# Fixed order for all sync-queue DMAs, one-DMA score exchange, and a new interleaving and PSUM bank rotation for the two Strassen-Winograd layers

A Trainium2 kernel in Tile, reviewed for correctness before it was run.

## The reference

~~~python
import numpy as np
import jax
import jax.numpy as jnp
def _softmax(x, axis=-1):
    return jax.nn.softmax(x, axis=axis)
def _gelu(x):
    return jax.nn.gelu(x, approximate=True)
def _silu(x):
    return jax.nn.silu(x)
def _sigmoid(x):
    return jax.nn.sigmoid(x)
def _layernorm(x, axis=-1, eps=1e-5):
    m = jnp.mean(x, axis=axis, keepdims=True)
    v = jnp.var(x, axis=axis, keepdims=True)
    return (x - m) / jnp.sqrt(v + eps)
def _scatter_add(tgt, idx, src, axis=0):
    return tgt.at[idx].add(src)
def _segment_sum(src, seg, n):
    return jax.ops.segment_sum(src, seg, n)
kernel_name = 'mk_adj_resnorm_d2_adj_512_bfedf4'
def setup_inputs(seed: int = 0):
    np.random.seed(seed)
    _w = jnp.asarray
    def _rec_inputs():
        import jax
        import jax.numpy as jnp
        _gk = jax.random.key(seed)
        x = -0.0003929 + 0.9999 * jax.random.normal(jax.random.fold_in(_gk, 1), (64, 256, 512), jnp.float32)
        _a = jax.random.bernoulli(jax.random.fold_in(_gk, 2), 0.125, (64, 256, 256))
        _a = jnp.logical_or(_a, jnp.swapaxes(_a, -1, -2))
        _a = jnp.logical_or(_a, jnp.eye(256, dtype=bool))
        _af = _a.astype(jnp.float32)
        _af = _af * jax.random.uniform(jax.random.fold_in(_gk, 3), (64, 256, 256), jnp.float32, 0.05, 1)
        adj = _af
        _nm = jnp.ones((64, 256), dtype=bool)
        nodemask = jnp.where(_nm, 1.0, 0.0).astype(jnp.float32)
        return x, adj, nodemask
    x, adj, nodemask = _rec_inputs()
    def _L0_gnn_setup():
        import jax, jax.numpy as jnp
        import numpy as np
        EPS = 1e-06
        key = jax.random.key(seed)
        k1, k2, k3 = jax.random.split(key, 3)
        B, N, F, O = (8, 4096, 512, 512)
        x = jax.random.normal(k1, (B, N, F), dtype=jnp.float32)
        adj = jax.random.uniform(k2, (B, N, N), dtype=jnp.float32)
        W = jax.random.normal(k3, (O, 2 * F), dtype=jnp.float32) * (1.0 / np.sqrt(2 * F))
        return {'x': x, 'adj': adj, 'W': W}
    _L0_gnn_all = _L0_gnn_setup()
    _L0_gnn_in = {k: v for k, v in _L0_gnn_all.items() if k in ('W', )}
    del _L0_gnn_all
    def _L1_gnn_setup():
        import jax, jax.numpy as jnp
        import numpy as np
        B, N, IN_DIM, ATT_DIM = (2, 8192, 512, 512)
        key = jax.random.key(seed)
        k1, k2, k3, k4 = jax.random.split(key, 4)
        X = jax.random.normal(k1, (B, N, IN_DIM), dtype=jnp.float32)
        adj = jax.random.uniform(k2, (B, N, N), dtype=jnp.float32)
        mask = jnp.ones((B, N), dtype=jnp.float32)
        Wqk = jax.random.normal(k3, (IN_DIM, 2 * ATT_DIM), dtype=jnp.float32) / np.sqrt(IN_DIM)
        Wv = jax.random.normal(k4, (IN_DIM, IN_DIM), dtype=jnp.float32) / np.sqrt(IN_DIM)
        return {'X': X, 'adj': adj, 'mask': mask, 'Wqk': Wqk, 'Wv': Wv}
    _L1_gnn_all = _L1_gnn_setup()
    _L1_gnn_in = {k: v for k, v in _L1_gnn_all.items() if k in ('Wqk', 'Wv', )}
    del _L1_gnn_all
    return {
        "x": x,
        "adj": adj,
        "nodemask": nodemask,
        "L0_gnn_W": _L0_gnn_in["W"],
        "L1_gnn_Wqk": _L1_gnn_in["Wqk"],
        "L1_gnn_Wv": _L1_gnn_in["Wv"],
    }
def reference(x, adj, nodemask, L0_gnn_W, L1_gnn_Wqk, L1_gnn_Wv):
    import jax
    import jax.numpy as jnp
    def _L0_gnn_ref(x, adj, W):
        import jax, jax.numpy as jnp
        import numpy as np
        EPS = 1e-06
        deg = jnp.sum(adj, axis=-1, keepdims=True)
        agg = jnp.einsum('bij,bjf->bif', adj, x) / jnp.maximum(deg, EPS)
        cat = jnp.concatenate([x, agg], axis=2)
        out = jnp.einsum('bnf,of->bno', cat, W)
        return jax.nn.relu(out)
    def _L1_gnn_ref(X, adj, mask, Wqk, Wv):
        import jax, jax.numpy as jnp
        import numpy as np
        B, N, IN_DIM, ATT_DIM = (2, 8192, 512, 512)
        qk = X @ Wqk
        q, k = jnp.split(qk, 2, axis=-1)
        v = X @ Wv
        att_dim = q.shape[-1]
        inv_scale = 1.0 / jnp.sqrt(jnp.float32(att_dim))
        k_m = k * mask[:, :, None]
        agg = jnp.einsum('bij,bjd->bid', adj, k_m)
        w = inv_scale * mask * jnp.einsum('bid,bid->bi', q, agg)
        L = jax.nn.softmax(w, axis=1)[:, :, None] * v
        return L
    x = _layernorm(x + _L0_gnn_ref(x, adj, L0_gnn_W), axis=-1)
    x = _layernorm(x + _L1_gnn_ref(x, adj, nodemask, L1_gnn_Wqk, L1_gnn_Wv), axis=-1)
    return x
~~~

## The kernel before

This version passed the check below.

~~~python
from collections import deque
from contextlib import ExitStack
import concourse.bass as bass
import concourse.tile as tile
from concourse import mybir
from concourse._compat import with_exitstack
from concourse.masks import make_identity
F32 = mybir.dt.float32
BF16 = mybir.dt.bfloat16
AF = mybir.ActivationFunctionType
OP = mybir.AluOpType
AX = mybir.AxisListType
P = 128
Q = 32
DEG_EPS = 1e-6
LN_EPS = 1e-5
A11, A21, A12, A22 = ((u, v) for u in range(2) for v in range(2))
S1, S2, S3, S4 = range(4)
class Side:
    def __init__(self, pool, name):
        self.pool, self.name = pool, name
        self.a = pool.tile([P, 2, 2, 2, 2, P], F32, name=name)
        self.s = self.i = None
    def open_sums(self):
        self.s = self.pool.tile([P, 2, 4, 2, P], F32, name=self.name + "_s")
        self.i = self.pool.tile([P, 4, 3, P], F32, name=self.name + "_i")
    def block(self, s, ks):
        return self.s[:, ks, s] if isinstance(s, int) else self.a[:, ks, s[0], :, s[1]]
    def chunk(self, s, k, e):
        return self.s[:, k, s, e] if isinstance(s, int) else self.a[:, k, s[0], e, s[1]]
    def first_row(self, k, e):
        return self.a[:, k, :, e, 0]
@with_exitstack
def resnorm_kernel(
    ctx: ExitStack,
    tc: tile.TileContext,
    x: bass.AP,
    x_t: bass.AP,
    adj: bass.AP,
    adj_t: bass.AP,
    mask_t: bass.AP,
    w_t: bass.AP,
    wqk_t: bass.AP,
    wv: bass.AP,
    out: bass.AP,
):
    nc = tc.nc
    B, N, F = x.shape
    A = wqk_t.shape[0] // 2
    NT, NF, NA = N // P, F // P, A // P
    H, HF = NF // 2, F // 2
    NP = B // 2
    assert NT == 2 and NF == 4 and B % 2 == 0
    inv_scale = 1.0 / float(A) ** 0.5
    nc.scalar.preload_act_table_set("natural_log_exp_and_others")
    const = ctx.enter_context(tc.tile_pool(name="const", bufs=1))
    pool = ctx.enter_context(tc.tile_pool(name="pool", bufs=1))
    small = ctx.enter_context(tc.tile_pool(name="small", bufs=4))
    psum = ctx.enter_context(tc.tile_pool(name="psum", bufs=1, space=bass.MemoryType.PSUM))
    dram = ctx.enter_context(tc.tile_pool(name="dram", bufs=2, space=bass.MemoryType.DRAM))
    banks = [[psum.tile([P, F], F32, name=f"bank{2 * n + k}") for k in range(2)] for n in range(4)]
    (adjs, rows, xs, Xs, rdegs, sumsA, sumsM, owns, ys, zs, aggs, vs, x1Ts, scores, columns, rows_d, rows_w,
     probs) = ({} for _ in range(18))
    late_work, spare = deque(), [0.0]
    def tick(us):
        spare[0] = min(spare[0] + us, 1.5)
        while late_work and spare[0] > 0.0:
            cost, work = late_work.popleft()
            spare[0] -= cost
            work()
    def flush():
        while late_work:
            late_work.popleft()[1]()
    def soon(us=0.7):
        spare[0] -= us
    def run(order, **units):
        for name in order.split():
            units[name].pop(0)()
    vector, placed = [None], [None]
    def mm(ps, a, b, start=False):
        i = nc.tensor.matmul(ps, a, b, start=start, stop=True, skip_group_check=True)
        tc.keep_in_program_order(i)
    def first(out, in_):
        return tc.keep_in_program_order(nc.sync.dma_start(out, in_))
    dma = [first]
    def load_adj(j):
        adjs[j] = pool.tile([P, 2, NT, N], F32, name="adj", bufs=2)
        for k in range(2):
            dma[0](adjs[j][:, k], adj_t[2 * j + k].rearrange("(t p) i -> p t i", p=P))
    def load_rows(j):
        rows[j] = pool.tile([P, 2 * NT * F], F32, name="turn")[:, :2 * NT * N].rearrange(
            "p (k t n) -> p k t n", k=2, t=NT)
        for k in range(2):
            dma[0](rows[j][:, k], adj[2 * j + k].rearrange("(t p) j -> p t j", p=P))
    def load_x(j):
        xs[j] = pool.tile([P, 2, NT, F], F32, name="x")
        for k in range(2):
            dma[0](xs[j][:, k], x[2 * j + k].rearrange("(t p) f -> p t f", p=P))
    def load_xT(j):
        Xs[j] = Side(pool, "xT")
        for k in range(2):
            dma[0](Xs[j].a[:, k].rearrange("p h e t n -> p (h e) (t n)"),
                   x_t[2 * j + k].rearrange("(c p) n -> p c n", p=P))
    w0 = const.tile([P, 2 * NF, F], F32, name="w0")
    w1 = const.tile([P, 2 * NF, F], F32, name="w1")
    setup = ExitStack()
    sp = setup.enter_context(tc.tile_pool(name="setup", bufs=1))
    wqk = sp.tile([P, 2 * NA, F], F32, name="wqk")
    for a in range(NA):
        src = wqk_t.rearrange("(h a p) f -> a p h f", p=P, h=2)[a]
        first(wqk.rearrange("p (h a) f -> a p h f", h=2)[a], src)
    w0_of = w_t.rearrange("(k h p) o -> k p h o", p=P, h=H)
    for k in (0, 2):
        first(w0[:, k * H:(k + 1) * H, :], w0_of[k])
    load_xT(0)
    for k in (3, 1):
        first(w0[:, k * H:(k + 1) * H, :], w0_of[k])
    load_adj(0)
    load_rows(0)
    load_x(0)
    mask_sb = const.tile([P, B, NT], F32, name="mask_sb")
    first(mask_sb, mask_t)
    first(w1[:, NF:, :], wv.rearrange("(c p) o -> p c o", p=P))
    dma[0] = nc.sync.dma_start
    ident = const.tile([P, P], F32, name="ident")
    make_identity(nc, ident)
    eps = const.tile([P, 1], F32, name="eps")
    nc.vector.memset(eps, LN_EPS)
    wide = [const.tile([P, Q], F32, name=f"wide{k}") for k in (0, 1)]
    for w in wide:
        nc.vector.memset(w, 0.0)
    ones = const.tile([1, P], BF16, name="ones")
    nc.vector.memset(ones, 1.0)
    def fill(pair):
        for k in range(2):
            mm(pair[k].rearrange("p (a n) -> p a n", n=P), ones,
               ones[:, None, :].to_broadcast([1, F // P, P]), start=True)
    for pair in banks:
        fill(pair)
    def weight_product(c, ps):
        def unit(a):
            def go():
                mm(ps, wqk[:, a, c * P:(c + 1) * P], wqk[:, NA + a, :], start=(a == 0))
                if a == NA - 1:
                    nc.scalar.copy(w1[:, c, :], ps)
                tick(0.85)
            return go
        return [unit(a) for a in range(NA)]
    def weight_sums(w, name):
        b11, b21, b12, b22 = (w[:, k * H:(k + 1) * H, :] for k in range(4))
        t1, t2, t4 = (const.tile([P, H, F], F32, name=f"{name}{k}") for k in (1, 2, 4))
        it = const.tile([P, 3, 3, HF], F32, name=f"{name}i")
        sides = {"B22": b22, "T2": t2, "T3": b12, "T4": t4}
        nc.vector.tensor_sub(t1, b12, b11)
        nc.vector.tensor_sub(t2, b22, t1)
        nc.vector.tensor_sub(b12, b22, b12)
        nc.vector.tensor_sub(t4, b21, t2)
        both = w[:, :NF, :].rearrange("p (h e) f -> p h e f", h=2)
        for b, k in ((both, slice(0, 2)), (t1[:, None], slice(2, 3))):
            c11, c12, c21, c22 = (b[:, :, e, h * HF:(h + 1) * HF] for e in range(2) for h in range(2))
            i1, i2, i4 = (it[:, r, k] for r in range(3))
            nc.vector.tensor_sub(i1, c12, c11)
            nc.vector.tensor_sub(i2, c22, i1)
            nc.vector.tensor_sub(c12, c22, c12)
            nc.vector.tensor_sub(i4, c21, i2)
        for n, (p, b) in enumerate((("P1", b11), ("P2", b21), ("P5", t1))):
            sides[p] = {"B11": b[:, 0, :HF], "B21": b[:, 1, :HF], "B22": b[:, 1, HF:], "T3": b[:, 0, HF:],
                        "T1": it[:, 0, n], "T2": it[:, 1, n], "T4": it[:, 2, n]}
        return sides
    def outer_sums(X, eng, ks=slice(0, 2)):
        if X.s is None:
            X.open_sums()
        a = lambda s: X.block(s, ks)
        eng.tensor_add(a(S1), a(A21), a(A22))
        eng.tensor_sub(a(S2), a(S1), a(A11))
        eng.tensor_sub(a(S3), a(A11), a(A21))
        eng.tensor_sub(a(S4), a(A12), a(S2))
    def inner_sums(X, eng):
        for ks, b in ((slice(0, 2), X.first_row), (slice(2, 3), lambda k, e: X.s[:, k, S1:S1 + 1, e])):
            a11, a12, a21, a22 = (b(k, e) for k in range(2) for e in range(2))
            i = [X.i[:, r, ks] for r in range(4)]
            eng.tensor_add(i[0], a21, a22)
            eng.tensor_sub(i[1], i[0], a11)
            eng.tensor_sub(i[2], a11, a21)
            eng.tensor_sub(i[3], a12, i[1])
    def adj_sums(j):
        a, s = adjs[j], pool.tile([P, 4, 2, P], F32, name="sa", bufs=2)
        a11, a21, a12, a22 = (a[:, :, t, h * P:(h + 1) * P] for t in range(2) for h in range(2))
        nc.gpsimd.tensor_add(s[:, 0], a21, a22)
        nc.gpsimd.tensor_sub(s[:, 1], s[:, 0], a11)
        nc.gpsimd.tensor_sub(s[:, 2], a11, a21)
        nc.gpsimd.tensor_sub(s[:, 3], a12, s[:, 1])
        return {"A11": a11, "A12": a12, "A22": a22, "S1": s[:, 0], "S2": s[:, 1], "S3": s[:, 2], "S4": s[:, 3]}
    def mask_adj(j):
        for k in range(2):
            for t in range(NT):
                nc.scalar.activation(adjs[j][:, k, t], adjs[j][:, k, t], AF.Copy,
                                     scale=mask_sb[:, 2 * j + k, t:t + 1])
    def degrees(j):
        deg = small.tile([P, 2, NT], F32, name="deg")
        r = rows.pop(j)
        for k in range(2):
            for t in range(NT):
                nc.scalar.activation(r[:, k, t], r[:, k, t], AF.Copy, accum_out=deg[:, k, t:t + 1])
        rdegs[j] = small.tile([P, 2, NT], F32, name="rdeg")
        nc.vector.tensor_scalar(rdegs[j], deg, DEG_EPS, None, op0=OP.max)
        nc.vector.reciprocal(rdegs[j], rdegs[j])
    def inner(p, X, sides, w, q, done=lambda fifth: None):
        n, block = {"P1": (0, A11), "P2": (1, A12), "P5": (2, S1)}[p]
        b = sides[p]
        s = lambda r: X.i[:, r, n]
        lo, hi = w[:, :HF], w[:, HF:]
        fifth = small.tile([P, HF], F32, name="fifth", bufs=2)
        def first_two():
            mm(hi, s(0), b["T1"], start=True)
            mm(lo, X.chunk(block, 0, 0), b["B11"])
            nc.scalar.copy(q[0][:, :HF], lo)
            tick(0.85)
        def second():
            mm(lo, s(1), b["T2"])
            nc.scalar.copy(q[0][:, HF:], lo)
            tick(0.43)
        def third():
            mm(lo, s(2), b["T3"])
            nc.scalar.copy(q[1].rearrange("p (h f) -> p h f", h=2),
                           lo[:, None, :].to_broadcast([P, 2, HF]))
            nc.scalar.copy(fifth, hi)
            mm(q[0][:, :HF], X.chunk(block, 0, 1), b["B21"])
            tick(0.85)
        def last_two():
            mm(q[1][:, :HF], X.chunk(block, 1, 1), b["T4"])
            mm(q[0][:, HF:], s(3), b["B22"])
            if p != "P2":
                for k in range(2):
                    nc.vector.tensor_add(q[k][:, HF:], q[k][:, HF:], fifth)
                soon(0.8)
            done(fifth)
            tick(0.85)
        return [first_two, second, third, last_two]
    def add_fifth(to, fifth):
        return nc.vector.tensor_add(to, to, fifth[:, None, :].to_broadcast([P, 2, HF])).ins
    def outer(ps, k, X, slot, b, done=None):
        def unit(e):
            def go():
                mm(ps[k], X.chunk(slot, k, e), b[:, e])
                if e == H - 1 and done:
                    done(k)
                tick(0.85)
            return go
        return [unit(e) for e in range(H)]
    def sums_T(val):
        b11, b12, b21, b22 = (val[:, :, t, h * HF:(h + 1) * HF] for t in range(NT) for h in range(2))
        tv = pool.tile([P, 4, 2, HF], F32, name="tv")
        t1, t2, t3, t4 = (tv[:, r] for r in range(4))
        nc.vector.tensor_sub(t1, b12, b11)
        nc.vector.tensor_sub(t2, b22, t1)
        nc.vector.tensor_sub(t3, b22, b12)
        nc.vector.tensor_sub(t4, b21, t2)
        soon(4.0)
        return {"B11": b11, "B21": b21, "B22": b22, "T1": t1, "T2": t2, "T3": t3, "T4": t4}
    def gather(a, w, dst, u, p5, p2):
        r11, r12, r21, r22 = (dst[:, :, t, h * HF:(h + 1) * HF] for t in range(NT) for h in range(2))
        def twice(ps, s, b, start=True):
            for k in range(2):
                mm(ps[:, k * HF:(k + 1) * HF], a[s][:, k], w[b][:, k], start=start and k == 0)
        def of(ps):
            return ps.rearrange("p (k f) -> p k f", k=2)
        def u1():
            twice(u, "A11", "B11")
            nc.scalar.copy(r11, of(u))
            tick(0.85)
        def g2():
            twice(p2, "A12", "B21")
            nc.vector.tensor_add(r11, of(p2), r11)
            soon()
            tick(0.85)
        def g5():
            twice(p5, "S1", "T1")
            tick(0.85)
        def u2():
            twice(u, "S2", "T2", start=False)
            nc.scalar.copy(r12, of(u))
            tick(0.85)
        def u3():
            twice(u, "S3", "T3", start=False)
            nc.scalar.copy(r22, of(u))
            nc.vector.tensor_add(r22, of(p5), r22)
            soon()
            tick(0.85)
        def g3():
            twice(p5, "S4", "B22", start=False)
            nc.vector.tensor_add(r12, of(p5), r12)
            soon()
            tick(0.85)
        def u4():
            twice(u, "A22", "T4", start=False)
            nc.scalar.copy(r21, of(u))
            tick(0.85)
        return dict(a=[u1], b=[g2], c=[g5], d=[u2], e=[u3], f=[g3], g=[u4])
    def layer_norm(src, mv, n):
        def stats(t):
            st = small.tile([P, 6], F32, name="st")
            nc.vector.bn_stats(st, src[:, t])
            nc.vector.bn_aggr(mv[:, t], st)
        def scale():
            rstd = small.tile([P, n], F32, name="rstd")
            nc.scalar.activation(rstd, mv[:, :, 1], AF.Ln, bias=eps)
            nc.scalar.activation(rstd, rstd, AF.Exp, scale=-0.5)
            shift = small.tile([P, n], F32, name="shift")
            nc.vector.scalar_tensor_tensor(shift, mv[:, :, 0], -1.0, rstd, op0=OP.mult, op1=OP.mult)
            for t in range(n):
                nc.scalar.activation(src[:, t], src[:, t], AF.Identity, bias=shift[:, t:t + 1],
                                     scale=rstd[:, t:t + 1])
        return [(0.8, lambda t=t: stats(t)) for t in range(n)], [(0.2, scale)]
    def norm0(j):
        own, z, rdeg = owns[j], zs.pop(j), rdegs.pop(j)
        x1Ts[j] = Side(pool, "x1T")
        work = []
        def combine(k, t):
            o = own[:, k, t]
            nc.vector.scalar_tensor_tensor(o, z[:, k, t], rdeg[:, k, t:t + 1], o, op0=OP.mult, op1=OP.add)
            nc.vector.scalar_tensor_tensor(o, o, 0.0, xs[j][:, k, t], op0=OP.max, op1=OP.add)
        for k in range(2):
            mv = small.tile([P, NT, 2], F32, name="mv")
            stats, scale = layer_norm(own[:, k], mv, NT)
            for t in range(NT):
                work += [(1.5, lambda k=k, t=t: combine(k, t)), stats[t]]
            work += scale
        if j < NP - 1:
            work.append((0.0, lambda: late_work.extendleft(reversed(transpose_rows(j)))))
        late_work.extend(work)
    def transpose_rows(j):
        sq = pool.tile([P, 2 * NT * F], F32, name="turn").rearrange(
            "p (b k c t q) -> p b k c t q", b=P // Q, k=2, c=NF, t=NT)
        to = x1Ts[j].a.rearrange("f k h e t (a q) -> f (k h e t) a q", q=Q)
        def turn(k, t):
            nc.vector.transpose(sq[:, :, k, :, t].rearrange("p b c q -> p c b q"), owns[j][:, k, t])
        def place():
            for a in range(P // Q):
                for b in range(P // Q):
                    placed[0] = nc.sync.dma_start(
                        to[b * Q:(b + 1) * Q, :, a],
                        sq[a * Q:(a + 1) * Q, b].rearrange("p k c t q -> p (k c t) q")).ins
        return [(0.7, lambda k=k, t=t: turn(k, t)) for k in range(2) for t in range(NT)] + [(0.0, place)]
    def scale_scores(j, to):
        nc.vector.scalar_tensor_tensor(to, scores.pop(j), inv_scale, mask_sb[:, 2 * j:2 * j + 2, :],
                                       op0=OP.mult, op1=OP.mult)
    def send_scores(j):
        w = columns[j] = wide[j % 2]
        scale_scores(j, w[:, :2 * NT].rearrange("p (k t) -> p k t", k=2))
        turned = small.tile([P, Q], F32, name="turned", bufs=2)
        nc.vector.transpose(turned, w)
        soon(0.4)
        d = dram.tile([2 * NT, P], F32, name="d")
        for a in range(P // Q):
            nc.sync.dma_start(d[:, a * Q:(a + 1) * Q], turned[a * Q:a * Q + 2 * NT, :])
        rows_d[j] = d
    def fetch_scores(j):
        row, d = small.tile([P, 2, N], F32, name="row", bufs=1), rows_d.pop(j)
        rows_w[j] = row
        with tc.issue_after(placed[0]):
            nc.sync.dma_start(row, d.rearrange("(k t) p -> k (t p)", k=2).partition_broadcast(P))
    def softmax(j):
        w, row = columns.pop(j), rows_w.pop(j)
        top = small.tile([P, 2], F32, name="top")
        nc.vector.reduce_max(top, row, axis=AX.X, negate=True)
        total = small.tile([P, 2], F32, name="total")
        p = probs[j] = small.tile([P, 2, NT], F32, name="probs", bufs=2)
        for k in range(2):
            nc.scalar.activation(row[:, k], row[:, k], AF.Exp, bias=top[:, k:k + 1],
                                 accum_out=total[:, k:k + 1])
            nc.scalar.activation(p[:, k], w[:, k * NT:(k + 1) * NT], AF.Exp, bias=top[:, k:k + 1])
        nc.vector.reciprocal(total, total)
        nc.vector.tensor_tensor(p, p, total[:, :, None].to_broadcast([P, 2, NT]), op=OP.mult)
    def finish(j):
        v, x1 = vs[j], owns.pop(j)
        work = []
        def add(k, t):
            nc.vector.scalar_tensor_tensor(v[k][:, t], v[k][:, t], probs[j][:, k, t:t + 1], x1[:, k, t],
                                           op0=OP.mult, op1=OP.add)
        def store(k):
            nc.sync.dma_start(out[2 * j + k].rearrange("(t p) f -> p t f", p=P), v[k])
        for k in range(2):
            mv = small.tile([P, NT, 2], F32, name="mv")
            stats, scale = layer_norm(v[k], mv, NT)
            for t in range(NT):
                work += [(0.7, lambda k=k, t=t: add(k, t)), stats[t]]
            work += scale + [(0.0, lambda k=k: store(k))]
        late_work.extend(work)
    def turn_last(X, x1, k, ps):
        for t in range(NT):
            for c in range(NF):
                tc.keep_in_program_order(
                    nc.tensor.transpose(ps[t][:, c * P:(c + 1) * P], x1[:, k, t, c * P:(c + 1) * P], ident))
            copy = nc.scalar.copy if t else nc.vector.tensor_copy
            copy(X.a[:, k, :, :, t].rearrange("p h e m -> p (h e) m"), ps[t].rearrange("p (c m) -> p c m", c=NF))
    def softmax_last(j, k, w, ps):
        wr = ps[0][:1, :N]
        for t in range(NT):
            tc.keep_in_program_order(nc.tensor.transpose(wr[:, t * P:(t + 1) * P], w[:, k, t:t + 1], ident))
        top = small.tile([1, 1], F32, name="top1", bufs=2)
        nc.vector.reduce_max(top, wr, axis=AX.X, negate=True)
        e = small.tile([P, HF], F32, name="fifth", bufs=2)[:1]
        total = small.tile([1, 1], F32, name="total1", bufs=2)
        nc.scalar.activation(e, wr, AF.Exp, bias=top, accum_out=total)
        nc.vector.reciprocal(total, total)
        nc.vector.tensor_scalar(e, e, total, None, op0=OP.mult)
        for t in range(NT):
            tc.keep_in_program_order(
                nc.tensor.transpose(ps[1][:, t:t + 1], e[:, t * P:(t + 1) * P], ident[:1, :1]))
        nc.vector.tensor_copy(probs[j][:, k], ps[1][:, :NT])
    def layer0(j, o, u, y):
        own, yt = owns[j], ys[j]
        def after_p1(fifth):
            for k in range(2):
                nc.scalar.copy(own[:, k, 0], u[k])
        def after_p2(fifth):
            for k in range(2):
                nc.vector.tensor_add(own[:, k, 0], o[k], own[:, k, 0])
            vector[0] = add_fifth(own[:, :, 0, HF:], fifth)
            soon(2.1)
        def after_p6(k):
            nc.scalar.copy(yt[:, k, 0], u[k])
        def after_p7(k):
            nc.scalar.copy(yt[:, k, 1], u[k])
            add = nc.vector.tensor_add(yt[:, k, 1], y[k], yt[:, k, 1])
            if k == 1:
                tc.keep_in_program_order(add)
            vector[0] = add.ins
            soon()
        def after_p4(k):
            nc.scalar.copy(own[:, k, 1], u[k])
        def after_p3(k):
            nc.vector.tensor_add(yt[:, k, 0], y[k], yt[:, k, 0])
            soon()
        return after_p1, after_p2, after_p3, after_p4, None, after_p6, after_p7
    def layer1(j, q, o, u, y):
        v, agg = vs[j], aggs[j]
        sc = scores[j] = small.tile([P, 2, NT], F32, name="scores", bufs=3)
        def dot(a, k, t):
            nc.vector.scalar_tensor_tensor(a, a, 1.0, agg[:, k, t], op0=OP.mult, op1=OP.mult,
                                           accum_out=sc[:, k, t:t + 1])
            soon()
        def after_p1(fifth):
            for k in range(2):
                nc.scalar.copy(q[:, k], u[k])
        def after_p2(fifth):
            for k in range(2):
                nc.vector.tensor_add(q[:, k], o[k], q[:, k])
            add_fifth(q[:, :, HF:], fifth)
            soon(2.1)
        def after_p6(k):
            nc.scalar.copy(v[k][:, 0], u[k])
        def after_p7(k):
            nc.scalar.copy(v[k][:, 1], u[k])
            nc.vector.tensor_add(v[k][:, 1], y[k], v[k][:, 1])
            soon()
        def after_agg():
            for k in range(2):
                dot(q[:, k], k, 0)
        def after_p4(k):
            dot(u[k], k, 1)
        def after_p3(k):
            nc.vector.tensor_add(v[k][:, 0], y[k], v[k][:, 0])
            soon()
        return after_p1, after_p2, after_p3, after_p4, after_agg, after_p6, after_p7
    def pairs(ps, X, slot, b, done):
        return outer(ps, 0, X, slot, b, done) + outer(ps, 1, X, slot, b, done)
    wp = banks[2]
    run("m m m m n n n n", m=weight_product(0, wp[0]), n=weight_product(1, wp[1]))
    W0 = weight_sums(w0, "t0_")
    outer_sums(Xs[0], nc.vector)
    inner_sums(Xs[0], nc.gpsimd)
    sumsA[0] = adj_sums(0)
    degrees(0)
    W1 = None
    pu, py, pf, pw = banks
    open1 = None
    late = None
    for j in range(NP):
        if j == 1:
            setup.close()
            late = ctx.enter_context(tc.tile_pool(name="late", bufs=1))
            W1 = weight_sums(w1, "t1_")
        X = Xs.pop(j)
        owns[j] = pool.tile([P, 2, NT, F], F32, name="own", bufs=3)
        if j > 0:
            load_adj(j)
            sumsA[j] = adj_sums(j)
        u, y, o = pf, pu, py
        if j == 0:
            rest = weight_product(2, py[0]) + weight_product(3, py[1])
            open1 = rest[:6]
        elif j == 1:
            open1 = [lambda: None] * 6
        ys[j] = pool.tile([P, 2, NT, F], F32, name="y")
        a1, a2, a3, a4, _, a6, a7 = layer0(j, o, u, y)
        run("i f i f f i f i", i=inner("P1", X, W0, pw[0], u, a1), f=open1)
        if j > 1:
            send_scores(j - 2)
        p6, p7 = pairs(u, X, S2, W0["T2"], a6), pairs(u, X, S3, W0["T3"], a7)
        run("i f i f p i p i", i=inner("P5", X, W0, pw[1], y), f=open1, p=p6)
        if j > 0:
            flush()
        if j > 1:
            fetch_scores(j - 2)
        if j > 0:
            with tc.issue_after(placed[0]):
                load_x(j)
        if j == 0:
            run("m m", m=rest[6:])
        run("i f i f f i f i", i=inner("P2", X, W0, pw[0], o, a2), f=p6 + p7[:2])
        if j > 0:
            with tc.issue_after(vector[0]):
                outer_sums(x1Ts[j - 1], nc.vector)
                inner_sums(x1Ts[j - 1], nc.gpsimd)
        p4, p3 = pairs(u, X, A22, W0["T4"], a4), pairs(y, X, S4, W0["B22"], a3)
        run("a a b b", a=p7[2:], b=p4)
        if j > 1:
            with tc.issue_after(vector[0]):
                softmax(j - 2)
            soon(1.5)
            finish(j - 2)
        run("c c c c b b", b=p4, c=p3)
        T = sums_T(ys[j])
        if j + 1 < NP:
            load_xT(j + 1)
            load_rows(j + 1)
        zs[j] = pool.tile([P, 2, NT, F], F32, name="z")
        g = gather(sumsA.pop(j), T, zs[j], pw[1], pw[0], o[0])
        if j == 0:
            run("a b c d e f g", **g)
        else:
            u2, o2, y2 = pf, pu, py
            Y = x1Ts.pop(j - 1)
            vs[j - 1] = [late.tile([P, NT, F], F32, name="v", bufs=2) for _ in range(2)]
            aggs[j - 1] = late.tile([P, 2, NT, F], F32, name="agg")
            b1, b2, b3, b4, b5, b6, b7 = layer1(j - 1, ys[j][:, :, 0], o2, u2, y2)
            p2 = inner("P2", Y, W1, o[0], o2, b2)
            h = pairs(u2, Y, S2, W1["T2"], b6)
            run("i a i b i c i d k e h k h g k h f k h", i=inner("P1", Y, W1, o[1], u2, b1), k=p2, h=h, **g)
        flush()
        norm0(j)
        mask_adj(j)
        sumsM[j] = adj_sums(j)
        if j + 1 < NP:
            outer_sums(Xs[j + 1], nc.gpsimd)
            inner_sums(Xs[j + 1], nc.gpsimd)
            degrees(j + 1)
        if j > 0:
            T = sums_T(owns[j - 1])
            g = gather(sumsM.pop(j - 1), T, aggs[j - 1], pw[0], pu[1], pu[0])
            open1 = pairs(u2, Y, A22, W1["T4"], b4) + pairs(y2, Y, S4, W1["B22"], b3)
            run("i a i b i c i d h h e h h g p f p", p=open1, i=inner("P5", Y, W1, pw[1], y2),
                h=pairs(u2, Y, S3, W1["T3"], b7), **g)
            b5()
            pu, pf = pf, pu
    j = NP - 1
    X = x1Ts[j]
    run("f f f f f f", f=open1)
    send_scores(j - 1)
    fetch_scores(j - 1)
    flush()
    T = sums_T(owns[j])
    for k in range(2):
        turn_last(X, owns[j], k, (pf, pw)[k])
        outer_sums(X, nc.vector, slice(k, k + 1))
    inner_sums(X, nc.gpsimd)
    softmax(j - 1)
    finish(j - 1)
    for pair in (pf, pw):
        fill(pair)
    u, o, y = pf, pu, py
    vs[j] = [late.tile([P, NT, F], F32, name="v", bufs=2) for _ in range(2)]
    aggs[j] = late.tile([P, 2, NT, F], F32, name="agg")
    q = pool.tile([P, 2, NT, F], F32, name="y")[:, :, 0]
    b1, b2, b3, b4, b5, b6, b7 = layer1(j, q, o, u, y)
    g = gather(sumsM.pop(j), T, aggs[j], pw[0], o[1], o[0])
    run("i a i b i c i d e f g", i=inner("P1", X, W1, pw[1], u, b1), **g)
    run("i h i h i h i h", i=inner("P5", X, W1, pw[0], y), h=pairs(u, X, S2, W1["T2"], b6))
    run("i h i h i h i h", i=inner("P2", X, W1, pw[1], o, b2), h=pairs(u, X, S3, W1["T3"], b7))
    b5()
    run("h h h h", h=pairs(u, X, A22, W1["T4"], b4))
    w = small.tile([P, 2, NT], F32, name="w", bufs=1)
    scale_scores(j, w)
    run("h h h h", h=pairs(y, X, S4, W1["B22"], b3))
    probs[j] = small.tile([P, 2, NT], F32, name="probs", bufs=2)
    for k in range(2):
        softmax_last(j, k, w, (pw, pu)[k])
    finish(j)
    flush()
def kernel(x, adj, nodemask, L0_gnn_W, L1_gnn_Wqk, L1_gnn_Wv):
    import numpy as np
    import concourse.bacc as bacc
    from concourse.bass_utils import run_bass_kernel_spmd
    B, N, F = x.shape
    nc = bacc.Bacc("TRN2", target_bir_lowering=False, num_devices=1, dynamic_dma_scratch_size=1024)
    given = {
        "x": np.ascontiguousarray(x),
        "x_t": np.ascontiguousarray(np.transpose(x, (0, 2, 1))),
        "adj": np.ascontiguousarray(adj),
        "adj_t": np.ascontiguousarray(np.transpose(adj, (0, 2, 1))),
        "mask_t": np.ascontiguousarray(np.transpose(np.reshape(nodemask, (B, N // P, P)), (2, 0, 1))),
        "w_t": np.ascontiguousarray(np.transpose(L0_gnn_W)),
        "wqk_t": np.ascontiguousarray(np.transpose(L1_gnn_Wqk)),
        "wv": np.ascontiguousarray(L1_gnn_Wv),
    }
    args = [nc.dram_tensor(n, a.shape, mybir.dt.from_np(a.dtype), kind="ExternalInput").ap()
            for n, a in given.items()]
    args.append(nc.dram_tensor("out", (B, N, F), F32, kind="ExternalOutput").ap())
    with tile.TileContext(nc) as tc:
        resnorm_kernel(tc, *args)
    r = run_bass_kernel_spmd(nc, [given], core_ids=[0])
    return r.results[0]["out"]
~~~

## The change

The change puts every load, placement copy, score transfer and store on the sync queue in program order. Prefetches of `x` now hang on the placement step instead of on `issue_after` edges, and those of `adj` rows, apart from `load_rows(1)`, hang on it too. The score round trip becomes one store of the whole transposed tile and one broadcast load, and the softmax reads that layout through a view. The product units of both layers are interleaved differently: layer 0's P5 runs beside its P1, layer 1's P2 is split over two runs in the loop, and `py`/`pu` swap each trip after the first. The aim is to keep TensorE busy while vector, scalar and DMA work hides behind it.

~~~diff
--- before.py
+++ after.py
@@ -75,32 +75,32 @@
         spare[0] -= us
     def run(order, **units):
         for name in order.split():
             units[name].pop(0)()
-    vector, placed = [None], [None]
+    vector = [None]
     def mm(ps, a, b, start=False):
         i = nc.tensor.matmul(ps, a, b, start=start, stop=True, skip_group_check=True)
         tc.keep_in_program_order(i)
     def first(out, in_):
         return tc.keep_in_program_order(nc.sync.dma_start(out, in_))
-    dma = [first]
+    send = first
     def load_adj(j):
         adjs[j] = pool.tile([P, 2, NT, N], F32, name="adj", bufs=2)
         for k in range(2):
-            dma[0](adjs[j][:, k], adj_t[2 * j + k].rearrange("(t p) i -> p t i", p=P))
+            first(adjs[j][:, k], adj_t[2 * j + k].rearrange("(t p) i -> p t i", p=P))
     def load_rows(j):
         rows[j] = pool.tile([P, 2 * NT * F], F32, name="turn")[:, :2 * NT * N].rearrange(
             "p (k t n) -> p k t n", k=2, t=NT)
         for k in range(2):
-            dma[0](rows[j][:, k], adj[2 * j + k].rearrange("(t p) j -> p t j", p=P))
+            first(rows[j][:, k], adj[2 * j + k].rearrange("(t p) j -> p t j", p=P))
     def load_x(j):
         xs[j] = pool.tile([P, 2, NT, F], F32, name="x")
         for k in range(2):
-            dma[0](xs[j][:, k], x[2 * j + k].rearrange("(t p) f -> p t f", p=P))
+            first(xs[j][:, k], x[2 * j + k].rearrange("(t p) f -> p t f", p=P))
     def load_xT(j):
         Xs[j] = Side(pool, "xT")
         for k in range(2):
-            dma[0](Xs[j].a[:, k].rearrange("p h e t n -> p (h e) (t n)"),
+            first(Xs[j].a[:, k].rearrange("p h e t n -> p (h e) (t n)"),
                    x_t[2 * j + k].rearrange("(c p) n -> p c n", p=P))
     w0 = const.tile([P, 2 * NF, F], F32, name="w0")
     w1 = const.tile([P, 2 * NF, F], F32, name="w1")
     setup = ExitStack()
@@ -120,9 +120,8 @@
     load_x(0)
     mask_sb = const.tile([P, B, NT], F32, name="mask_sb")
     first(mask_sb, mask_t)
     first(w1[:, NF:, :], wv.rearrange("(c p) o -> p c o", p=P))
-    dma[0] = nc.sync.dma_start
     ident = const.tile([P, P], F32, name="ident")
     make_identity(nc, ident)
     eps = const.tile([P, 1], F32, name="eps")
     nc.vector.memset(eps, LN_EPS)
@@ -209,9 +208,9 @@
         n, block = {"P1": (0, A11), "P2": (1, A12), "P5": (2, S1)}[p]
         b = sides[p]
         s = lambda r: X.i[:, r, n]
         lo, hi = w[:, :HF], w[:, HF:]
-        fifth = small.tile([P, HF], F32, name="fifth", bufs=2)
+        fifth = []
         def first_two():
             mm(hi, s(0), b["T1"], start=True)
             mm(lo, X.chunk(block, 0, 0), b["B11"])
             nc.scalar.copy(q[0][:, :HF], lo)
@@ -223,19 +222,20 @@
         def third():
             mm(lo, s(2), b["T3"])
             nc.scalar.copy(q[1].rearrange("p (h f) -> p h f", h=2),
                            lo[:, None, :].to_broadcast([P, 2, HF]))
-            nc.scalar.copy(fifth, hi)
+            fifth.append(small.tile([P, HF], F32, name="fifth", bufs=3))
+            nc.scalar.copy(fifth[0], hi)
             mm(q[0][:, :HF], X.chunk(block, 0, 1), b["B21"])
             tick(0.85)
         def last_two():
             mm(q[1][:, :HF], X.chunk(block, 1, 1), b["T4"])
             mm(q[0][:, HF:], s(3), b["B22"])
             if p != "P2":
                 for k in range(2):
-                    nc.vector.tensor_add(q[k][:, HF:], q[k][:, HF:], fifth)
+                    nc.vector.tensor_add(q[k][:, HF:], q[k][:, HF:], fifth[0])
                 soon(0.8)
-            done(fifth)
+            done(fifth[0])
             tick(0.85)
         return [first_two, second, third, last_two]
     def add_fifth(to, fifth):
         return nc.vector.tensor_add(to, to, fifth[:, None, :].to_broadcast([P, 2, HF])).ins
@@ -337,11 +337,15 @@
             nc.vector.transpose(sq[:, :, k, :, t].rearrange("p b c q -> p c b q"), owns[j][:, k, t])
         def place():
             for a in range(P // Q):
                 for b in range(P // Q):
-                    placed[0] = nc.sync.dma_start(
-                        to[b * Q:(b + 1) * Q, :, a],
-                        sq[a * Q:(a + 1) * Q, b].rearrange("p k c t q -> p (k c t) q")).ins
+                    send(to[b * Q:(b + 1) * Q, :, a],
+                         sq[a * Q:(a + 1) * Q, b].rearrange("p k c t q -> p (k c t) q"))
+                if a == 0 and j > 0:
+                    fetch_scores(j - 1)
+            load_x(j + 1)
+            if j + 2 < NP:
+                load_rows(j + 2)
         return [(0.7, lambda k=k, t=t: turn(k, t)) for k in range(2) for t in range(NT)] + [(0.0, place)]
     def scale_scores(j, to):
         nc.vector.scalar_tensor_tensor(to, scores.pop(j), inv_scale, mask_sb[:, 2 * j:2 * j + 2, :],
                                        op0=OP.mult, op1=OP.mult)
@@ -350,25 +354,23 @@
         scale_scores(j, w[:, :2 * NT].rearrange("p (k t) -> p k t", k=2))
         turned = small.tile([P, Q], F32, name="turned", bufs=2)
         nc.vector.transpose(turned, w)
         soon(0.4)
-        d = dram.tile([2 * NT, P], F32, name="d")
-        for a in range(P // Q):
-            nc.sync.dma_start(d[:, a * Q:(a + 1) * Q], turned[a * Q:a * Q + 2 * NT, :])
-        rows_d[j] = d
+        d = rows_d[j] = dram.tile([P, Q], F32, name="d")
+        send(d, turned)
     def fetch_scores(j):
-        row, d = small.tile([P, 2, N], F32, name="row", bufs=1), rows_d.pop(j)
-        rows_w[j] = row
-        with tc.issue_after(placed[0]):
-            nc.sync.dma_start(row, d.rearrange("(k t) p -> k (t p)", k=2).partition_broadcast(P))
+        row = rows_w[j] = small.tile([P, P // Q, 2 * NT * Q], F32, name="row", bufs=1)
+        d = rows_d.pop(j).rearrange("(a c) q -> a c q", c=Q)[:, :2 * NT, :]
+        send(row, d.rearrange("a c q -> a (c q)").partition_broadcast(P))
     def softmax(j):
         w, row = columns.pop(j), rows_w.pop(j)
         top = small.tile([P, 2], F32, name="top")
-        nc.vector.reduce_max(top, row, axis=AX.X, negate=True)
+        rk = row.rearrange("p a (k c) -> p k a c", k=2)
+        vector[0] = nc.vector.reduce_max(top, rk, axis=AX.XY, negate=True).ins
         total = small.tile([P, 2], F32, name="total")
         p = probs[j] = small.tile([P, 2, NT], F32, name="probs", bufs=2)
         for k in range(2):
-            nc.scalar.activation(row[:, k], row[:, k], AF.Exp, bias=top[:, k:k + 1],
+            nc.scalar.activation(rk[:, k], rk[:, k], AF.Exp, bias=top[:, k:k + 1],
                                  accum_out=total[:, k:k + 1])
             nc.scalar.activation(p[:, k], w[:, k * NT:(k + 1) * NT], AF.Exp, bias=top[:, k:k + 1])
         nc.vector.reciprocal(total, total)
         nc.vector.tensor_tensor(p, p, total[:, :, None].to_broadcast([P, 2, NT]), op=OP.mult)
@@ -378,9 +380,9 @@
         def add(k, t):
             nc.vector.scalar_tensor_tensor(v[k][:, t], v[k][:, t], probs[j][:, k, t:t + 1], x1[:, k, t],
                                            op0=OP.mult, op1=OP.add)
         def store(k):
-            nc.sync.dma_start(out[2 * j + k].rearrange("(t p) f -> p t f", p=P), v[k])
+            first(out[2 * j + k].rearrange("(t p) f -> p t f", p=P), v[k])
         for k in range(2):
             mv = small.tile([P, NT, 2], F32, name="mv")
             stats, scale = layer_norm(v[k], mv, NT)
             for t in range(NT):
@@ -399,9 +401,9 @@
         for t in range(NT):
             tc.keep_in_program_order(nc.tensor.transpose(wr[:, t * P:(t + 1) * P], w[:, k, t:t + 1], ident))
         top = small.tile([1, 1], F32, name="top1", bufs=2)
         nc.vector.reduce_max(top, wr, axis=AX.X, negate=True)
-        e = small.tile([P, HF], F32, name="fifth", bufs=2)[:1]
+        e = small.tile([P, HF], F32, name="fifth", bufs=3)[:1]
         total = small.tile([1, 1], F32, name="total1", bufs=2)
         nc.scalar.activation(e, wr, AF.Exp, bias=top, accum_out=total)
         nc.vector.reciprocal(total, total)
         nc.vector.tensor_scalar(e, e, total, None, op0=OP.mult)
@@ -416,27 +418,27 @@
                 nc.scalar.copy(own[:, k, 0], u[k])
         def after_p2(fifth):
             for k in range(2):
                 nc.vector.tensor_add(own[:, k, 0], o[k], own[:, k, 0])
-            vector[0] = add_fifth(own[:, :, 0, HF:], fifth)
+            add_fifth(own[:, :, 0, HF:], fifth)
             soon(2.1)
         def after_p6(k):
             nc.scalar.copy(yt[:, k, 0], u[k])
         def after_p7(k):
             nc.scalar.copy(yt[:, k, 1], u[k])
             add = nc.vector.tensor_add(yt[:, k, 1], y[k], yt[:, k, 1])
-            if k == 1:
-                tc.keep_in_program_order(add)
             vector[0] = add.ins
             soon()
         def after_p4(k):
             nc.scalar.copy(own[:, k, 1], u[k])
         def after_p3(k):
             nc.vector.tensor_add(yt[:, k, 0], y[k], yt[:, k, 0])
             soon()
-        return after_p1, after_p2, after_p3, after_p4, None, after_p6, after_p7
+        def after_p5(fifth):
+            pass
+        return after_p1, after_p2, after_p3, after_p4, after_p5, after_p6, after_p7
     def layer1(j, q, o, u, y):
-        v, agg = vs[j], aggs[j]
+        agg = aggs[j]
         sc = scores[j] = small.tile([P, 2, NT], F32, name="scores", bufs=3)
         def dot(a, k, t):
             nc.vector.scalar_tensor_tensor(a, a, 1.0, agg[:, k, t], op0=OP.mult, op1=OP.mult,
                                            accum_out=sc[:, k, t:t + 1])
@@ -449,22 +451,24 @@
                 nc.vector.tensor_add(q[:, k], o[k], q[:, k])
             add_fifth(q[:, :, HF:], fifth)
             soon(2.1)
         def after_p6(k):
-            nc.scalar.copy(v[k][:, 0], u[k])
+            nc.scalar.copy(vs[j][k][:, 0], u[k])
         def after_p7(k):
-            nc.scalar.copy(v[k][:, 1], u[k])
-            nc.vector.tensor_add(v[k][:, 1], y[k], v[k][:, 1])
-            soon()
+            nc.scalar.copy(vs[j][k][:, 1], u[k])
+        def after_p5(fifth):
+            for k in range(2):
+                nc.vector.tensor_add(vs[j][k][:, 1], y[k], vs[j][k][:, 1])
+            soon(1.4)
         def after_agg():
             for k in range(2):
                 dot(q[:, k], k, 0)
         def after_p4(k):
             dot(u[k], k, 1)
         def after_p3(k):
-            nc.vector.tensor_add(v[k][:, 0], y[k], v[k][:, 0])
+            nc.vector.tensor_add(vs[j][k][:, 0], y[k], vs[j][k][:, 0])
             soon()
-        return after_p1, after_p2, after_p3, after_p4, after_agg, after_p6, after_p7
+        return after_p1, after_p2, after_p3, after_p4, after_p5, after_p6, after_p7, after_agg
     def pairs(ps, X, slot, b, done):
         return outer(ps, 0, X, slot, b, done) + outer(ps, 1, X, slot, b, done)
     wp = banks[2]
     run("m m m m n n n n", m=weight_product(0, wp[0]), n=weight_product(1, wp[1]))
@@ -486,61 +490,59 @@
         owns[j] = pool.tile([P, 2, NT, F], F32, name="own", bufs=3)
         if j > 0:
             load_adj(j)
             sumsA[j] = adj_sums(j)
-        u, y, o = pf, pu, py
+        u, y, o = pf, py, pu
+        ys[j] = pool.tile([P, 2, NT, F], F32, name="y")
+        a1, a2, a3, a4, a5, a6, a7 = layer0(j, o, u, y)
+        i = inner("P1", X, W0, pw[0], u, a1)
+        k = inner("P5", X, W0, pw[1], y, a5)
+        m = inner("P2", X, W0, pw[0], o, a2)
+        p, q = pairs(u, X, S2, W0["T2"], a6), pairs(u, X, S3, W0["T3"], a7)
+        r, s = pairs(y, X, S4, W0["B22"], a3), pairs(u, X, A22, W0["T4"], a4)
         if j == 0:
-            rest = weight_product(2, py[0]) + weight_product(3, py[1])
-            open1 = rest[:6]
+            f = weight_product(2, pu[0]) + weight_product(3, pu[1])
+            run("i f k f i f k f i f k i f k f f", i=i, k=k, f=f)
         elif j == 1:
-            open1 = [lambda: None] * 6
-        ys[j] = pool.tile([P, 2, NT, F], F32, name="y")
-        a1, a2, a3, a4, _, a6, a7 = layer0(j, o, u, y)
-        run("i f i f f i f i", i=inner("P1", X, W0, pw[0], u, a1), f=open1)
-        if j > 1:
+            run("i k i k i k i k", i=i, k=k)
+        else:
+            run("i f k f", i=i, k=k, f=open1)
             send_scores(j - 2)
-        p6, p7 = pairs(u, X, S2, W0["T2"], a6), pairs(u, X, S3, W0["T3"], a7)
-        run("i f i f p i p i", i=inner("P5", X, W0, pw[1], y), f=open1, p=p6)
-        if j > 0:
-            flush()
-        if j > 1:
-            fetch_scores(j - 2)
-        if j > 0:
-            with tc.issue_after(placed[0]):
-                load_x(j)
-        if j == 0:
-            run("m m", m=rest[6:])
-        run("i f i f f i f i", i=inner("P2", X, W0, pw[0], o, a2), f=p6 + p7[:2])
-        if j > 0:
-            with tc.issue_after(vector[0]):
-                outer_sums(x1Ts[j - 1], nc.vector)
-                inner_sums(x1Ts[j - 1], nc.gpsimd)
-        p4, p3 = pairs(u, X, A22, W0["T4"], a4), pairs(y, X, S4, W0["B22"], a3)
-        run("a a b b", a=p7[2:], b=p4)
+            run("i f k f i f k i f k", i=i, k=k, f=open1)
+        flush()
+        run("m p p m p p", m=m, p=p)
         if j > 1:
             with tc.issue_after(vector[0]):
                 softmax(j - 2)
             soon(1.5)
             finish(j - 2)
-        run("c c c c b b", b=p4, c=p3)
+        run("m q q q q m", m=m, q=q)
+        if j > 0:
+            with tc.issue_after(vector[0]):
+                outer_sums(x1Ts[j - 1], nc.vector)
+                inner_sums(x1Ts[j - 1], nc.gpsimd)
+            soon(3.4)
+        run("r r r r", r=r)
         T = sums_T(ys[j])
+        zs[j] = pool.tile([P, 2, NT, F], F32, name="z")
+        g = gather(sumsA.pop(j), T, zs[j], pw[1], y[1], y[0])
+        if j == 0:
+            run("s s a b s c d s e g f", s=s, **g)
+        else:
+            u2, o2, y2 = o, pf, y
+            Y = x1Ts.pop(j - 1)
+            aggs[j - 1] = late.tile([P, 2, NT, F], F32, name="agg")
+            b1, b2, b3, b4, b5, b6, b7, b8 = layer1(j - 1, ys[j][:, :, 0], o2, u2, y2)
+            jj = inner("P1", Y, W1, pw[0], u2, b1)
+            k = inner("P2", Y, W1, pw[0], o2, b2)
+            run("s s j a b s j c d s j e k j g k f", s=s, j=jj, k=k, **g)
         if j + 1 < NP:
             load_xT(j + 1)
-            load_rows(j + 1)
-        zs[j] = pool.tile([P, 2, NT, F], F32, name="z")
-        g = gather(sumsA.pop(j), T, zs[j], pw[1], pw[0], o[0])
-        if j == 0:
-            run("a b c d e f g", **g)
-        else:
-            u2, o2, y2 = pf, pu, py
-            Y = x1Ts.pop(j - 1)
+            if j == 0:
+                load_rows(1)
+        flush()
+        if j > 0:
             vs[j - 1] = [late.tile([P, NT, F], F32, name="v", bufs=2) for _ in range(2)]
-            aggs[j - 1] = late.tile([P, 2, NT, F], F32, name="agg")
-            b1, b2, b3, b4, b5, b6, b7 = layer1(j - 1, ys[j][:, :, 0], o2, u2, y2)
-            p2 = inner("P2", Y, W1, o[0], o2, b2)
-            h = pairs(u2, Y, S2, W1["T2"], b6)
-            run("i a i b i c i d k e h k h g k h f k h", i=inner("P1", Y, W1, o[1], u2, b1), k=p2, h=h, **g)
-        flush()
         norm0(j)
         mask_adj(j)
         sumsM[j] = adj_sums(j)
         if j + 1 < NP:
@@ -548,14 +550,15 @@
             inner_sums(Xs[j + 1], nc.gpsimd)
             degrees(j + 1)
         if j > 0:
             T = sums_T(owns[j - 1])
-            g = gather(sumsM.pop(j - 1), T, aggs[j - 1], pw[0], pu[1], pu[0])
+            g = gather(sumsM.pop(j - 1), T, aggs[j - 1], pw[0], o2[1], o2[0])
+            h, q = pairs(u2, Y, S2, W1["T2"], b6), pairs(u2, Y, S3, W1["T3"], b7)
+            n = inner("P5", Y, W1, pw[1], y2, b5)
             open1 = pairs(u2, Y, A22, W1["T4"], b4) + pairs(y2, Y, S4, W1["B22"], b3)
-            run("i a i b i c i d h h e h h g p f p", p=open1, i=inner("P5", Y, W1, pw[1], y2),
-                h=pairs(u2, Y, S3, W1["T3"], b7), **g)
-            b5()
-            pu, pf = pf, pu
+            run("k h h n k h h a n b q q d n c e q q n g f p p", k=k, h=h, n=n, q=q, p=open1, **g)
+            b8()
+            py, pu = pu, py
     j = NP - 1
     X = x1Ts[j]
     run("f f f f f f", f=open1)
     send_scores(j - 1)
@@ -570,17 +573,19 @@
     finish(j - 1)
     for pair in (pf, pw):
         fill(pair)
     u, o, y = pf, pu, py
-    vs[j] = [late.tile([P, NT, F], F32, name="v", bufs=2) for _ in range(2)]
     aggs[j] = late.tile([P, 2, NT, F], F32, name="agg")
     q = pool.tile([P, 2, NT, F], F32, name="y")[:, :, 0]
-    b1, b2, b3, b4, b5, b6, b7 = layer1(j, q, o, u, y)
+    b1, b2, b3, b4, b5, b6, b7, b8 = layer1(j, q, o, u, y)
     g = gather(sumsM.pop(j), T, aggs[j], pw[0], o[1], o[0])
     run("i a i b i c i d e f g", i=inner("P1", X, W1, pw[1], u, b1), **g)
-    run("i h i h i h i h", i=inner("P5", X, W1, pw[0], y), h=pairs(u, X, S2, W1["T2"], b6))
-    run("i h i h i h i h", i=inner("P2", X, W1, pw[1], o, b2), h=pairs(u, X, S3, W1["T3"], b7))
-    b5()
+    flush()
+    vs[j] = [late.tile([P, NT, F], F32, name="v", bufs=2) for _ in range(2)]
+    h, q = pairs(u, X, S2, W1["T2"], b6), pairs(u, X, S3, W1["T3"], b7)
+    run("m h i h m h i h m q i q m q q i", m=inner("P2", X, W1, pw[1], o, b2), h=h, q=q,
+        i=inner("P5", X, W1, pw[0], y, b5))
+    b8()
     run("h h h h", h=pairs(u, X, A22, W1["T4"], b4))
     w = small.tile([P, 2, NT], F32, name="w", bufs=1)
     scale_scores(j, w)
     run("h h h h", h=pairs(y, X, S4, W1["B22"], b3))
~~~

## The check

The check is the build for the chip, then a run in the instruction-level simulator with its race detector on. The run must end, and the outputs must be finite and agree with the reference within bounds. The ways it can end:

A. it passes
B. a data race: two accesses to the same memory (SBUF, PSUM or DRAM) that nothing orders, a PSUM bank conflict among them
C. a semaphore race: a wait that different increments can meet, or an increment or clear that is not ordered with a wait and can change what the wait sees
D. deadlock or hang: instructions wait on each other for ever, whether the build finds the cycle, the simulator stops, or the run times out
E. NaN or inf turns up in an output or on the way
F. wrong values: finite, but they differ from the reference by more than the check allows
G. a read of memory that was never written or still holds another tile's data, or an access out of bounds
H. the build refuses the kernel: no space, an operand or instruction that the hardware rules do not allow, or a check of the builder such as low-precision accumulation
I. the chip stops the program with an error

## The review, before the run

**DMA order and deadlock.** A fixed sync order can hang only if a DMA needs something traced after it.
- `load_adj(j)` needs `adjs[j-2]`, last read by the masked gather of trip j-1.
- `load_x(j+1)` follows every `combine(j)`.
- `load_rows(j+2)` follows the sixteen reads of `sq`, so "turn" alternates rows, `sq`, rows.
- `load_xT(j+1)` follows the `s` units.
- "v" is allocated after `flush()`, so the old stores come first.
- "sa" is unchanged: `sumsM[j]` takes the slot that `sumsA[j]` has just freed.

Every edge points backward.

**`place` against `send_scores`.** `fetch_scores(j - 1)` inside `place` pops `rows_d`, so `place(j)` must not run before `send_scores(j-1)` of the next trip.
- The queue ahead of `place` costs 2 × 4.8 + 2.8 = 12.4.
- Steady spare entering the tail is about 0.5. Then `sums_T` takes 4.0, the long run nets 12.0, `b8` takes 1.4 and "i f k f" gives 2.7, for about 9.8.
- For j=1 the start is capped at 1.5, which gives about 10.8.

Both stay below 12.4, so `place` lands in the later run. Both `A22` units that read the old `x1T` are traced by then.

**PSUM roles.**
- After `py, pu = pu, py`, P5 writes the old `u2`. Its first copy hits bank 0, whose dot was traced in "p p". Bank 1 is written in `third`, after the second `f` and its dot.
- P2 writes the old `y2` only after all six `f`.
- In the loop layer 1's P1 and P2 share `pw[0]`. P2 starts after P1's `third` has copied out `lo` and `hi`, and nothing touches `pw[0]` before P2's `third`.
- `o2 = pf` is free because all four `s` precede the first `k`.
- Gather uses `pw[1]`, `y[1]`, `y[0]`, then `pw[0]`, `o2[1]`, `o2[0]`, each after its last reader.

**Written-bits.** Every `start=True` unit ends with both halves of the bank written. The accumulations onto scalar-copied seeds therefore still find set bits. `fill` restores `pf` and `pw` after the last transposes.

**Unit counts.** i, k and m are 4 each. `open1` is 2 + 2 + 4 = 8. h, q and n are 4 each, and layer 1's k is 2 + 2. Gather keeps c before e and f. Trip 0 has eight `f`. The tail run has 4 of each.

**Algebra.** `after_p5` runs after all S3 copies and before S4 accumulates into `y`. Layer 0 reads P5 in `after_p7` before `r`. `after_p1` overwrites `ys[:, :, 0]` after unit `a` read B11.

**Scores.** The block transpose gives `d[32a+c, q] = w[32a+q, c]`. Keeping c < 4 and merging (c q) gives strides 1024 and 1, matching `row` as [P, 4, 128]. Splitting 128 into k × 64 selects columns 2k and 2k+1, so the XY maximum and the accumulated sum cover all 256 nodes. `d`, `turned` and `row` are fully written. `row` has one slot, freed by the previous softmax.

**Small tiles.** "fifth" is allocated in `third`, and both users say `bufs=3`. `own` has three slots for at most three live tiles.

**Space.** One more "fifth" slot adds 1024 bytes. Counting 32-byte padding:
- const 77344
- pool 126976
- small 6720
- late 16384
- total 227424

224 KiB less the 1024-byte scratch is 228352, so under 1 KiB remains. It fits, narrowly.

**DRAM read after write.** After the loop the send and the fetch of `d` are neighbours in the kept order. The Trainium skill's page "DMA: Bandwidth & Descriptors" says queue order alone does not order such a pair. The tracked dependency on the `d` tile must supply the wait, and nothing in the change removes it.

**Least trust.** The SBUF margin, then that adjacent DRAM pair.

A 0.83, B 0.03, C 0.01, D 0.04, E 0.01, F 0.02, G 0.01, H 0.05, I 0.00.

Forecast: A.

## The result

The version passed the check. It also gave the right result on a Trainium2 chip.

## An earlier try

An earlier version of this change read memory that it had not written, or went out of bounds:

~~~text
RuntimeError: Attempt to read data for sbuf tensor v_11967 (id: 1721) accessed memory that's potentially conflicting with
  - v_11701 (line 533, id: 1685)
~~~

From that version to this one:

~~~diff
--- before.py
+++ after.py
@@ -437,7 +437,7 @@
             pass
         return after_p1, after_p2, after_p3, after_p4, after_p5, after_p6, after_p7
     def layer1(j, q, o, u, y):
-        v, agg = vs[j], aggs[j]
+        agg = aggs[j]
         sc = scores[j] = small.tile([P, 2, NT], F32, name="scores", bufs=3)
         def dot(a, k, t):
             nc.vector.scalar_tensor_tensor(a, a, 1.0, agg[:, k, t], op0=OP.mult, op1=OP.mult,
@@ -452,12 +452,12 @@
             add_fifth(q[:, :, HF:], fifth)
             soon(2.1)
         def after_p6(k):
-            nc.scalar.copy(v[k][:, 0], u[k])
+            nc.scalar.copy(vs[j][k][:, 0], u[k])
         def after_p7(k):
-            nc.scalar.copy(v[k][:, 1], u[k])
+            nc.scalar.copy(vs[j][k][:, 1], u[k])
         def after_p5(fifth):
             for k in range(2):
-                nc.vector.tensor_add(v[k][:, 1], y[k], v[k][:, 1])
+                nc.vector.tensor_add(vs[j][k][:, 1], y[k], vs[j][k][:, 1])
             soon(1.4)
         def after_agg():
             for k in range(2):
@@ -465,7 +465,7 @@
         def after_p4(k):
             dot(u[k], k, 1)
         def after_p3(k):
-            nc.vector.tensor_add(v[k][:, 0], y[k], v[k][:, 0])
+            nc.vector.tensor_add(vs[j][k][:, 0], y[k], vs[j][k][:, 0])
             soon()
         return after_p1, after_p2, after_p3, after_p4, after_p5, after_p6, after_p7, after_agg
     def pairs(ps, X, slot, b, done):
@@ -530,7 +530,6 @@
         else:
             u2, o2, y2 = o, pf, y
             Y = x1Ts.pop(j - 1)
-            vs[j - 1] = [late.tile([P, NT, F], F32, name="v", bufs=2) for _ in range(2)]
             aggs[j - 1] = late.tile([P, 2, NT, F], F32, name="agg")
             b1, b2, b3, b4, b5, b6, b7, b8 = layer1(j - 1, ys[j][:, :, 0], o2, u2, y2)
             jj = inner("P1", Y, W1, pw[0], u2, b1)
@@ -541,6 +540,8 @@
             if j == 0:
                 load_rows(1)
         flush()
+        if j > 0:
+            vs[j - 1] = [late.tile([P, NT, F], F32, name="v", bufs=2) for _ in range(2)]
         norm0(j)
         mask_adj(j)
         sumsM[j] = adj_sums(j)
@@ -573,14 +574,15 @@
     for pair in (pf, pw):
         fill(pair)
     u, o, y = pf, pu, py
-    vs[j] = [late.tile([P, NT, F], F32, name="v", bufs=2) for _ in range(2)]
     aggs[j] = late.tile([P, 2, NT, F], F32, name="agg")
     q = pool.tile([P, 2, NT, F], F32, name="y")[:, :, 0]
     b1, b2, b3, b4, b5, b6, b7, b8 = layer1(j, q, o, u, y)
     g = gather(sumsM.pop(j), T, aggs[j], pw[0], o[1], o[0])
     run("i a i b i c i d e f g", i=inner("P1", X, W1, pw[1], u, b1), **g)
+    flush()
+    vs[j] = [late.tile([P, NT, F], F32, name="v", bufs=2) for _ in range(2)]
     h, q = pairs(u, X, S2, W1["T2"], b6), pairs(u, X, S3, W1["T3"], b7)
-    run("m h i h m h i h m q i q m q i q", m=inner("P2", X, W1, pw[1], o, b2), h=h, q=q,
+    run("m h i h m h i h m q i q m q q i", m=inner("P2", X, W1, pw[1], o, b2), h=h, q=q,
         i=inner("P5", X, W1, pw[0], y, b5))
     b8()
     run("h h h h", h=pairs(u, X, A22, W1["T4"], b4))
~~~

## Which parts matter

Each of these was run through the same check:

- the change without its part at lines 366 to 403 (from `nc.vector.reduce_max(top, row, axis=AX.X, negate=True)`) of the kernel before: was refused by the build ("AssertionError: tensor_reduce output free size mismatch: expected 4 elements per partition for axis=X, but output has 2 elements. Input shape: (128, 4, 128), output shape: (128, 2) /   line 616, in kernel: resnorm_kernel(tc, *args) /   line 514, in resnorm_kernel: softmax(j - 2)")

## Why

**P5 and the S3 copies (the place an earlier try broke).** Layer 1's `after_p7` now only copies: `nc.scalar.copy(vs[j][k][:, 1], u[k])`. The add moved to `after_p5`, which reads that half for both k. So P5's fourth unit must be traced after the fourth `q`, whose `done` is `after_p7(1)`.

- The tail's run is "m h i h m h i h m q i q m q q i". The `q` units stand at 10, 12, 14, 15 and the last `i` at 16.
- The earlier try ended "m q i q m q i q", with the last `i` at 15 and the last `q` at 16. `after_p5` then read `vs[j][1][:, 1]` one unit before anything wrote it.
- The loop's run has `q` at 11, 12, 17, 18 and the last `n` at 19. The diff between the tries leaves it alone.

The message fits this. The tile being read has the higher id, and its bytes still conflict with a `v` from line 533, which was the loop's allocation in that version. That points to a new tile read before its write, not an old tile used too late.

The same step also moved the `v` allocation behind `flush()`, so that all of the previous pair's adds and stores are traced first. No run separates the two repairs. Whether the move was needed is not settled.

**Score layout.** `d` now holds the whole transposed tile, and `row` is [P, 4, 128]. The view `row.rearrange("p a (k c) -> p k a c", k=2)` gives each k the 64 values of its two columns per block. `axis=AX.XY` then reduces all 256.

Without the part at `softmax`, the build refused the kernel: the old reduction over X left 4 values per partition where the output has 2. So the layout and the reduction must change together.

**`place` and `send_scores`.** `place` calls `fetch_scores(j - 1)`, which pops `rows_d`. The queue ahead of it costs 2 × 4.8 + 4 × 0.7 = 12.4. From `norm0` to `send_scores` the budget is the starting spare (at most 1.5) − 4.0 + 12.0 − 1.4 + 2.7, at most 10.8. A popped key that was not there would have stopped the build. The margin rests on the costs given to `tick`, `soon` and the work queue, not on an assertion.

**Shared PSUM bank.** In the loop layer 1's P1 and P2 both use `pw[0]`. In "s s j a b s j c d s j e k j g k f" the first `k` follows the third `j`, which has copied out `lo` and `hi`. P2's last copy-out is the first unit of the next run, and gather takes `pw[0]` at `a`, eighth there. The Trainium skill's "PSUM — Partial Sum Buffer" says a starting matmul clears the written-bits of its whole bank. A `k` before the third `j` would therefore overwrite `hi` and clear the bits under `lo` (not run).

**Fixed sync order.** Each DMA kept in order needs only work traced before it: `load_x(j + 1)` follows the `combine` calls, and `load_rows(j + 2)` follows the sixteen reads of `sq`. The build and the run show no cycle.

**Score round trip through DRAM.** In the tail the store to `d` and the load from it stand next to each other on one queue. What orders them is the dependency tracked on the tile `d`. The race detector reported nothing.

**Space.** The third "fifth" slot fits, since the build accepted it. No output shows the remaining margin. Whether two slots would do, or allocation at the top of `inner`, was not run.

## On a chip

The chip run gave the right result, so what stays open is repetition: one good run cannot show that a DMA pair is safe at every timing. The skill page "DMA: Bandwidth & Descriptors" says two DMAs on one queue are not ordered for a read after a write, so the store and load of `d` depend on a completion wait; the generated waits are not shown.

## The review in hindsight

The forecast was right. The steps that bear on the earlier failure were "`after_p5` runs after all S3 copies and before S4 accumulates into `y`", together with ""v" is allocated after `flush()`": these are the two places that changed between the earlier try and this version. The budget for `place` and the rearranged softmax were also worked out with numbers.

One real weakness is that the first of those sentences was stated without positions, while the count offered for the tail was "The tail run has 4 of each." The earlier try's tail also had four of each and still read a half of `v` before its copy. The two run strings differ only in the order of the last `q` and the last `i`. That place deserved to be ranked as a risk; "Least trust" went to the SBUF margin and the DRAM pair, and neither is where the earlier try failed.

## What to carry to other kernels

When an add moves from one product's callback to another's, write out the position of each unit in every run string and check that the last writer stands before the reader; equal unit counts do not show it. Check the tail separately from the loop, because its string is its own. When a buffer's layout changes, follow it to every reduction and view that consumes it, since here the layout without its reader did not build.
